# A change to a kernel

A Trainium2 kernel in Tile. Each change is traced through the code before it is run; then its result is given, and at the end why.

## The inputs

From the reference program:

~~~python
kernel_name = 'mk_gps_d2_gnn_r8_40cd40'
~~~

The reference program's inputs, by name, type and shape:

~~~text
x: float32 [1250, 512]
src: int32 [40000]
dst: int32 [40000]
edge_attr_8: float32 [40000, 8]
L0_gnn_Wq: float32 [512, 512]
L0_gnn_bq: float32 [512]
L0_gnn_Wk: float32 [512, 512]
L0_gnn_bk: float32 [512]
L0_gnn_Wv: float32 [512, 512]
L0_gnn_bv: float32 [512]
L0_gnn_Wo: float32 [512, 512]
L0_gnn_bo: float32 [512]
L0_gnn_ln_att_g: float32 [512]
L0_gnn_ln_att_b: float32 [512]
L0_gnn_ln_ff_g: float32 [512]
L0_gnn_ln_ff_b: float32 [512]
L0_gnn_W1: float32 [1024, 512]
L0_gnn_b1: float32 [1024]
L0_gnn_W2: float32 [512, 1024]
L0_gnn_b2: float32 [512]
L0_mix_Wq: float32 [512, 8, 64]
L0_mix_bq: float32 [8, 64]
L0_mix_Wk: float32 [512, 8, 64]
L0_mix_bk: float32 [8, 64]
L0_mix_Wv: float32 [512, 8, 64]
L0_mix_bv: float32 [8, 64]
L0_mix_Wo: float32 [8, 64, 512]
L0_mix_bo: float32 [512]
L0_mix_ln1_scale: float32 [512]
L0_mix_ln1_bias: float32 [512]
L0_mix_W1: float32 [512, 256]
L0_mix_b1: float32 [256]
L0_mix_W2: float32 [256, 512]
L0_mix_b2: float32 [512]
L0_mix_ln2_scale: float32 [512]
L0_mix_ln2_bias: float32 [512]
L0_ffn_ln_g: float32 [512]
L0_ffn_ln_b: float32 [512]
L0_ffn_Wq: float32 [512, 512]
L0_ffn_Wk: float32 [512, 512]
L0_ffn_Wv: float32 [512, 512]
L0_ffn_Wo: float32 [512, 512]
L0_ffn_qn_g: float32 [64]
L0_ffn_kn_g: float32 [64]
L0_ffn_gate_W: float32 [512, 8]
L0_ffn_gate_b: float32 [8]
L0_ffn_W1: float32 [8, 512, 256]
L0_ffn_b1: float32 [8, 256]
L0_ffn_W2: float32 [8, 256, 512]
L0_ffn_b2: float32 [8, 512]
L1_gnn_W_gcn: float32 [512, 512]
L1_gnn_b_gcn: float32 [512]
L1_gnn_W_dense: float32 [512, 512]
L1_gnn_b_dense: float32 [512]
L1_mix_w_qkv: float32 [1536, 512]
L1_mix_w_proj: float32 [512, 512]
L1_mix_b_proj: float32 [512]
L1_mix_w_q: float32 [8, 64]
L1_mix_w_k: float32 [8, 64]
L1_ffn_w_q: float32 [512, 512]
L1_ffn_keys: float32 [8, 256, 2, 32]
L1_ffn_weight_down_embed: float32 [8192, 512]
L1_ffn_weight_up_embed: float32 [8192, 512]
~~~

## The kernel

This version passes the check below. Parts that the changes do not touch are left out, as marked.

~~~python
import math
from contextlib import ExitStack
import numpy as np
import concourse.bass as bass
import concourse.tile as tile
from concourse import mybir
from concourse.masks import make_identity
from concourse._compat import with_exitstack
F32 = mybir.dt.float32
BF16 = mybir.dt.bfloat16
I32 = mybir.dt.int32
U32 = mybir.dt.uint32
AF = mybir.ActivationFunctionType
OP = mybir.AluOpType
# ... lines 15 to 18 left out
P = 128
N = 1250
NP = 1280
NT = NP // P
TAIL = N - (NT - 1) * P
C = 512
KC = C // P
# ... lines 26 to 41 left out
CHUNKS = ((0, 512), (512, 512), (1024, 256))
GROUPS = ((0, 4), (4, 4), (8, 2))
NEXP = 8
# ... lines 45 to 59 left out
def tile_gps_layers(ctx: ExitStack, tc: tile.TileContext, a, out):
    nc = tc.nc
    const = ctx.enter_context(tc.tile_pool(name="const", bufs=1))
# ... lines 63 to 69 left out
    def ps_tr(shape=(P, 512), name="tr"):
        return psum.tile(list(shape), F32, tag="tr", bufs=2, name=name)
    ident = const.tile([P, P], F32, name="ident")
# ... lines 73 to 78 left out
    spread = const.tile([H, KC, P], F32, name="spread")
# ... lines 80 to 96 left out
    def col(name, j=0, n=1, p0=0, p1=P):
        c0 = COLS[name][0] + j
        return cols[p0:p1, c0:c0 + n]
# ... lines 100 to 133 left out
    def transposed(dst, tiles, t, gain=None, shift=None):
        ps = ps_tr((P, KC, P))
        for c in range(KC):
            nc.tensor.transpose(ps[:, c, :], tiles[:, c * P:(c + 1) * P], ident)
        to = dst[:, :, t * P:(t + 1) * P]
# ... lines 139 to 147 left out
    def node_mm(ps, xT, t, w, n0=0, n1=C):
# ... lines 149 to 196 left out
    nc.vector.scalar_tensor_tensor(key, key, float(NP), dstf, op0=OP.mult, op1=OP.add)
# ... lines 198 to 205 left out
    for c0 in range(0, EC, P):
        cn = min(P, EC - c0)
        ps = ps_tr((P, P))
# ... lines 209 to 214 left out
    ps = ps_tr((P, P))
# ... lines 216 to 218 left out
    ps = ps_tr((P, P))
# ... lines 220 to 238 left out
    def scatter_edges():
# ... lines 240 to 266 left out
        def scatter(acc, cnt, c0, g, place):
            tot = pew.tile([P, B, CH], F32, name="tot", bufs=NB)
            nc.vector.tensor_reduce(tot[:, :g], acc[:, :g].rearrange("p c (t n) -> p c n t", t=3),
                                    axis=AX.X, op=OP.add)
# ... lines 271 to 276 left out
            for c in range(g):
# ... lines 278 to 284 left out
                cur.append(st)
            scattered.append(cur)
        even = None
        for c0 in range(0, EC, G):
# ... lines 289 to 302 left out
            if og:
# ... lines 304 to 313 left out
                nc.vector.tensor_reduce(cnt[:, :og], cnts[:, :3 if ng else 2, :og].rearrange("p k c -> p c k"),
                                        axis=AX.X, op=OP.add)
# ... lines 316 to 321 left out
    with tc.tile_pool(name="mix", bufs=1) as pm, tc.tile_pool(name="mixw", bufs=2) as pw:
# ... lines 323 to 331 left out
        xnT = pm.tile([P, KC, NP], F32, tag="a", name="xnT")
# ... lines 333 to 346 left out
        nc.vector.tensor_scalar_add(bqe, col("mix_bq", 0, 4), eps)
# ... lines 348 to 374 left out
        qpT = pm.tile([P, KC, NP], F32, tag="c", name="qpT")
        for c0, cn in CHUNKS:
# ... lines 377 to 387 left out
        hT = pm.tile([P, KC, NP], F32, tag="a", name="hT")
# ... lines 389 to 410 left out
        hid = pm.tile([P, 2, NP], F32, tag="c", name="hid")
        for c0, cn in CHUNKS:
            for m in range(2):
                ps = ps_mm()
                chan_mm(ps[:, :cn], w1, m, hT, c0, cn)
                nc.scalar.activation(hid[:, m, c0:c0 + cn], ps[:, :cn], AF.Relu, bias=col("mix_b1", m))
# ... lines 417 to 432 left out
    kT = pg.tile([P, KC, NP], F32, name="kT")
    va = pg.tile([P, NT, C], F32, name="gva")
    with tc.tile_pool(name="gqkv", bufs=2) as pq:
# ... lines 436 to 439 left out
        zT = pq.tile([P, KC, NP], F32, name="zT", bufs=1)
        for t in range(NT):
            z = pq.tile([P, C], F32, tag="z", name="z")
            norm(pq, z, xn[:, t, :], 1e-5, "lnz")
            transposed(zT, z, t, "att_g", "att_b")
# ... lines 445 to 447 left out
        for c0, cn in CHUNKS:
            for m in range(KC):
                ps = ps_mm()
                chan_mm(ps[:, :cn], wk, m, zT, c0, cn)
                nc.vector.tensor_scalar(kT[:, m, c0:c0 + cn], ps[:, :cn], col("gnn_bk", m), None, op0=OP.add)
                ps = ps_mm()
                chan_mm(ps[:, :cn], wq, m, zT, c0, cn)
                qs = pq.tile([P, 512], F32, tag="qs", name="qs", bufs=3)
                nc.scalar.activation(qs[:, :cn], ps[:, :cn], AF.Identity, bias=col("gnn_bq", m))
                nc.sync.dma_start(q_d[:, m, c0:c0 + cn], qs[:, :cn])
                pump(1)
        for t in range(NT):
            ps = ps_mm()
            node_mm(ps, zT, t, wv)
# ... lines 462 to 467 left out
        for m in range(KC):
# ... lines 469 to 471 left out
            nc.scalar.copy(qs, ps)
            nc.sync.dma_start(wgd_d[:, m, :], qs)
            pump(1)
        ps = ps_mm()
        mm(ps, [(col("gcn_b", c).to_broadcast([P, P]), wd[:, c, :]) for c in range(KC)])
# ... lines 477 to 481 left out
        nc.vector.tensor_tensor(bd, own_head, col("l1_wq", 0, 4)[:, :, None].to_broadcast([P, KC, H]), op=OP.mult)
        ps = ps_tr((P, KC, H))
        for m in range(KC):
            mm(ps[:, m, :], [(wqn[:, c, m * P:(m + 1) * P], bd[:, c, :]) for c in range(KC)])
        nc.scalar.copy(fold_q[:, :, :H], ps)
# ... lines 487 to 490 left out
    adj_v = adj[0:NKEY, :].rearrange("(s d) c -> s (d c)", d=NP)
    with (tc.tile_pool(name="gatt", bufs=1) as pa, tc.tile_pool(name="gattw", bufs=2) as pw,
          tc.tile_pool(name="gpsum", bufs=1, space=PSUM) as psum):
        tiles, scores, weights = {}, {}, {}
        def ps_one():
            return psum.tile([P, KC, P], F32, tag="one", bufs=2, name="one")
        def load_tile(t):
            sl = pw.tile([P, NP, CH], F32, tag="slab", name="slab")
# ... lines 499 to 503 left out
            tiles[t] = [sl, q]
        def count(t):
            cnt = pa.tile([P, NP], F32, name="cnt")
            nc.scalar.copy(cnt, tiles[t][0][:, :, H])
            nc.sync.dma_start(cnt_d[t * P:(t + 1) * P, :], cnt)
            nc.gpsimd.dma_start(deg_d, cnt, **({"accum_op": OP.add} if t else {}))
            none = pw.tile([P, NP], BF16, tag="none", name="none")
            tiles[t] += [none, pw.tile([P, H], F32, tag="den", name="den")]
            return cnt
        def mark(t, cnt):
            nc.vector.tensor_scalar(tiles[t][2], cnt, 0.0, -BIG, op0=OP.is_equal, op1=OP.mult)
        def score(t, m):
            q = tiles[t][1]
# ... lines 517 to 522 left out
        def maxima(t, m):
            none, sc, exs = tiles[t][2], scores.pop((t, m)), []
            low = pw.tile([P, 2], F32, tag="low", name="low")
            for e in range(2):
                ex = pw.tile([P, NP], F32, tag="ex", name="ex", bufs=6)
                nc.vector.tensor_tensor_reduce(
                    out=ex, in0=sc[e][:, :NP], in1=none, scale=-0.125, scalar=-LOWEST,
                    op0=OP.add, op1=OP.min, accum_out=low[:, e:e + 1])
                exs.append(ex)
# ... lines 532 to 537 left out
        def weigh(t, m):
            sl, den = tiles[t][0], tiles[t][3]
            exs = scores.pop((t, m))[0]
# ... lines 541 to 545 left out
        def turn(t, m, e):
            wT = pw.tile([P, NT, P], F32, tag="wT", name="wT", bufs=3)
            for d0, dn in GROUPS:
                ps = ps_one()
                for k in range(dn):
                    nc.tensor.transpose(ps[:, k, :], weights[t, m][e][:, (d0 + k) * P:(d0 + k + 1) * P], ident)
                nc.scalar.copy(wT[:, d0:d0 + dn, :], ps[:, :dn])
            weights[t, m][e] = wT
        def values(t, m):
            turned = weights.pop((t, m))
            av = ps_one()
            for d in range(NT):
                for e in range(2):
                    hd = 2 * m + e
                    nc.tensor.matmul(av[half(e), 0, :], lhsT=va[:, d, hd * D:(hd + 1) * D], rhs=turned[e][:, d, :],
                                     start=d == 0, stop=d == NT - 1)
            return av
        def keep(t, m, av):
            if m == 0:
                tiles[t].append(pw.tile([P, KC, P], F32, tag="attT", name="attT"))
            nc.scalar.copy(tiles[t][4][:, m, :], av[:, 0, :])
        def divisors(t):
            den = tiles[t][3]
            nc.vector.scalar_tensor_tensor(den, den, 0.0, den, op0=OP.is_equal, op1=OP.add)
            nc.vector.reciprocal(den, den)
            ps = ps_one()
            nc.tensor.transpose(ps[:H, 0, :], den, ident)
# ... lines 573 to 585 stand in the diff
        n = len(steps)
        def stage(i, back):
            return steps[i - back] if 0 <= i - back < n else None
        load_tile(0)
# ... lines 590 to 602 stand in the diff
                if nxt:
                    score(*nxt)
                if now:
                    exponentials(*now)
                    if now[1] == KC - 1 and now[0] + 1 < NT:
                        cnt = count(now[0] + 1)
                if turned:
                    keep(*turned, av)
                if last:
                    weigh(*last)
                    turn(*last, 0)
                if now and now[1] == KC - 1 and now[0] + 1 < NT:
                    mark(now[0] + 1, cnt)
# ... lines 616 to 622 stand in the diff
        return psum.tile(list(shape), F32, tag="acc", bufs=2, name=name)
    X = ctx.enter_context(tc.tile_pool(name="X", bufs=1)).tile([P, NT, C], F32, name="X")
    s_y = ctx.enter_context(ExitStack())
    yT = s_y.enter_context(tc.tile_pool(name="fy", bufs=1)).tile([P, KC, NP], F32, name="yT")
    s_fw = s_y.enter_context(ExitStack())
    pfw = s_fw.enter_context(tc.tile_pool(name="fw", bufs=1, side="right"))
    hmv = pfw.tile([P, NT, 2], F32, name="hmv")
    hr = pfw.tile([P, NT], F32, name="hr")
    def two_norms(pool, t0, t1):
        n = t1 - t0
        for t in range(t0, t1):
            st = pool.tile([P, 6], F32, tag="ln_st", name="lnast")
            nc.vector.bn_stats(st, X[:, t, :])
            nc.vector.bn_aggr(hmv[:, t, :], st)
        v = hmv[:, t0:t1, 1]
# ... lines 638 to 642 left out
        nc.vector.tensor_mul(hr[:, t0:t1], r1, r2)
    def node_norm(pool, t, x_t, eps, name):
# ... lines 645 to 651 left out
        nc.scalar.activation(s, w, AF.Sqrt)
        r = pool.tile([P, 2], F32, tag="nn_r", name=name + "r")
        nc.vector.reciprocal(r[:, 0:1], s)
        nc.vector.tensor_scalar(s, r[:, 0:1], r[:, 0:1], w, op0=OP.mult, op1=OP.mult)
        nc.vector.tensor_scalar(s, s, -0.5, 1.5, op0=OP.mult, op1=OP.add)
        nc.vector.tensor_scalar(r[:, 0:1], r[:, 0:1], s, None, op0=OP.mult)
# ... lines 658 to 663 stand in the diff
            attT = pw.tile([P, KC, P], F32, tag="attT", name="attT", bufs=5)
            nc.sync.dma_start(attT, att_d[:, :, t * P:(t + 1) * P])
            xb = pw.tile([P, C], F32, tag="xb", name="xb", bufs=5)
            nc.sync.dma_start(xb, xb_d[t * P:(t + 1) * P, :])
            inputs[t] = attT, xb
        def fetch_xm(t):
            inputs[t] = pw.tile([P, C], F32, tag="xm", name="xm")
            nc.sync.dma_start(inputs[t], xm_d[t * P:(t + 1) * P, :])
        def first_layer(c, m):
            c0, cn = CHUNKS[c]
            if m == 0:
                hTs[c] = pw.tile([P, 8, 512], F32, tag="hT", name="hT")
            ps = ps_mm()
            chan_mm(ps[:, :cn], w1, m, zT, c0, cn)
            nc.scalar.activation(hTs[c][:, m, :cn], ps[:, :cn], AF.Silu, bias=col("gnn_b1", m))
# ... lines 679 to 685 stand in the diff
                if t < NT:
                    attT, xb = inputs.pop(t)
                    ps = ps_mm()
                    node_mm(ps, attT, 0, wo)
                    nc.vector.tensor_tensor(X[:, t, :], ps, xb, op=OP.add)
                    if t + 5 < NT:
                        fetch(t + 5)
                    r = node_norm(pw, t, X[:, t, :], 1e-5, "lnf")
                    zs[t] = pw.tile([P, C], F32, tag="z", name="z", bufs=3)
                    nc.scalar.activation(zs[t], X[:, t, :], AF.Identity, scale=r[:, 0:1], bias=r[:, 1:2])
                if t == 3:
                    w2 = load_w(pf, "gnn_W2T", 8, C, tag="w2")
                if t > 1:
                    x = t - 2
                    z = zs.pop(x)
                    ps = ps_tr((P, KC, P))
                    for c in range(KC):
                        nc.tensor.transpose(ps[:, c, :], z[:, c * P:(c + 1) * P], ident)
                    to = zT[:, :, x * P:(x + 1) * P]
                    for c in range(KC):
                        if c % 2:
                            nc.scalar.activation(to[:, c, :], ps[:, c, :], AF.Identity, scale=col("ff_g", c),
                                                 bias=col("ff_b", c))
# ... lines 709 to 719 stand in the diff
                    if c + 1 < len(CHUNKS):
                        for m in range(8 * k // n, 8 * (k + 1) // n):
                            first_layer(c + 1, m)
                    ps = ps_mm()
                    node_mm(ps, hTs[c], k, w2)
                    nc.vector.tensor_tensor(X[:, t, :], ps, X[:, t, :], op=OP.add)
# ... lines 726 to 742 stand in the diff
    with (tc.tile_pool(name="fatt", bufs=1) as pf, tc.tile_pool(name="fattw", bufs=2) as pw,
          tc.tile_pool(name="fpsum", bufs=1, space=PSUM) as psum):
        wk, wq, wv, wo = fw
        gains = pf.tile([P, 2], F32, name="gains")
        for x, name in enumerate(("kn_g", "qn_g")):
            g0 = COLS[name][0]
# ... lines 749 to 753 left out
        nc.sync.dma_start(gw[:, :, :NEXP], a["L0_ffn_gate_W"].rearrange("(c p) o -> p c o", p=P))
        gb = rows_bc(pmw, a["L0_ffn_gate_b"], 1, NEXP, name="gb")
        eb2 = pmw.tile([P, C], F32, name="eb2", bufs=1)
        for j in range(P // HG):
            nc.sync.dma_start(eb2[j * HG:j * HG + NEXP, :], a["L0_ffn_b2"])
# ... lines 759 to 763 left out
        cmask = pf.tile([P, NP], BF16, name="cmask")
        nc.vector.memset(cmask, 0.0)
        nc.vector.tensor_scalar(cmask[:, NP - P:], diff, 0.0, -BIG, op0=OP.is_gt, op1=OP.mult)
        kT = pf.tile([P, KC, NP], F32, name="fkT")
        va = pf.tile([P, NT, C], F32, name="fva")
        prep, tiles, scores, weights = {}, {}, {}, {}
# ... lines 770 to 773 left out
        def hx(t):
            z = prep[t]["z"]
            ps = ps_one("hx")
            for c in range(KC):
                nc.tensor.transpose(ps[:, c, :], z[:, c * P:(c + 1) * P], ident)
            h = prep[t]["h"] = pw.tile([P, KC, P], F32, tag="h", name="h")
            for c in range(KC):
                if c < 2:
                    nc.scalar.activation(h[:, c, :], ps[:, c, :], AF.Identity, scale=col("hx_g", c),
                                         bias=col("hx_b", c))
                else:
                    nc.vector.tensor_scalar(h[:, c, :], ps[:, c, :], col("hx_g", c), col("hx_b", c),
# ... lines 786 to 790 left out
        def heads(t, x, w):
# ... lines 792 to 795 left out
            nc.scalar.copy(prep[t]["kq"][:, x], ps)
            nc.scalar.activation(prep[t]["sq"][:, x], prep[t]["kq"][:, x], AF.Square)
        def unit_sums(t):
            ss = prep[t]["ss"] = pw.tile([P, 2 * H], F32, tag="ss", name="ss")
            nc.vector.tensor_reduce(ss, prep[t]["sq"].rearrange("p x (h d) -> p (x h) d", h=H), axis=AX.X,
# ... lines 801 to 805 left out
        def unit_scales(t):
            w, s = prep[t].pop("ss"), prep[t].pop("root")
# ... lines 808 to 815 left out
        def turn_heads(t):
            qt = pw.tile([P, KC, P], F32, tag="qt", name="qt")
            kq = prep.pop(t)["kq"]
            for x, to in ((0, kT[:, :, t * P:(t + 1) * P]), (1, qt)):
                ps = ps_one("ut")
                for m in range(KC):
                    nc.tensor.transpose(ps[:, m, :], kq[:, x, m * P:(m + 1) * P], ident)
                nc.scalar.activation(to, ps, AF.Copy, scale=gains[:, x:x + 1])
            tiles[t] = {"q": qt}
        def blocks(t):
            return [(d0, min(512, (t + 1) * P - d0)) for d0 in range(0, (t + 1) * P, 512)]
        def score(t, m):
            scores[t, m] = []
            for d0, dn in blocks(t):
                sc = [flat(ps_one("sc")) for _ in range(2)]
                for e in range(2):
                    nc.tensor.matmul(sc[e][:, :dn], lhsT=tiles[t]["q"][half(e), m, :],
                                     rhs=kT[half(e), m, d0:d0 + dn], start=True, stop=True)
                scores[t, m].append(sc)
        def maxima(t, m):
            n = (t + 1) * P
            sc, nb = scores.pop((t, m)), len(blocks(t))
            if m == 0:
                tiles[t]["den"] = pw.tile([P, H], F32, tag="den", name="den")
            low = pw.tile([P, 2, 3], F32, tag="low", name="low")
            exs = [pw.tile([P, NP], F32, tag="ex", name="ex", bufs=4) for _ in range(2)]
            for k, (d0, dn) in enumerate(blocks(t)):
                for e in range(2):
                    nc.vector.tensor_tensor_reduce(
                        out=exs[e][:, d0:d0 + dn], in0=sc[k][e][:, :dn], in1=cmask[:, NP - n + d0:NP - n + d0 + dn],
                        scale=-0.125, scalar=-LOWEST, op0=OP.add, op1=OP.min, accum_out=low[:, e, k:k + 1])
            if nb > 1:
                least = pw.tile([P, 2], F32, tag="least", name="least")
                nc.vector.tensor_reduce(least, low[:, :, :nb], axis=AX.X, op=OP.min)
# ... lines 850 to 853 left out
        def exponentials(t, m):
            n = (t + 1) * P
            exs, low = scores.pop((t, m))
            for e in range(2):
                hd = 2 * m + e
                nc.scalar.activation(exs[e][:, :n], exs[e][:, :n], AF.Exp, bias=low[:, e:e + 1], scale=-1.0,
                                     accum_out=tiles[t]["den"][:, hd:hd + 1])
            weights[t, m] = exs
        def turn(t, m, e):
            wT = pw.tile([P, NT, P], F32, tag="wT", name="wT", bufs=3)
            for d0 in range(0, t + 1, 4):
                dn = min(4, t + 1 - d0)
                ps = ps_one()
                for k in range(dn):
                    nc.tensor.transpose(ps[:, k, :], weights[t, m][e][:, (d0 + k) * P:(d0 + k + 1) * P], ident)
                if e:
                    nc.vector.tensor_copy(wT[:, d0:d0 + dn, :], ps[:, :dn])
                else:
                    nc.scalar.copy(wT[:, d0:d0 + dn, :], ps[:, :dn])
            weights[t, m][e] = wT
        def values(t, m):
            turned = weights.pop((t, m))
            av = ps_one("av")
            for d in range(t + 1):
                for e in range(2):
                    hd = 2 * m + e
                    nc.tensor.matmul(av[half(e), 0, :], lhsT=va[:, d, hd * D:(hd + 1) * D], rhs=turned[e][:, d, :],
                                     start=d == 0, stop=d == t)
            if m == 0:
                tiles[t]["att"] = pw.tile([P, KC, P], F32, tag="attT", name="attT")
            nc.scalar.copy(tiles[t]["att"][:, m, :], av[:, 0, :])
        def divisors(t):
            den = tiles[t]["den"]
            nc.vector.reciprocal(den, den)
            ps = ps_one("den")
            nc.tensor.transpose(ps[:H, 0, :], den, ident)
            tiles[t]["rd"] = pw.tile([H, P], F32, tag="rd", name="rd")
            nc.scalar.copy(tiles[t]["rd"], ps[:H, 0, :])
        def divide(t):
            ps = ps_one("bc")
            for m in range(KC):
                nc.tensor.matmul(ps[:, m, :], lhsT=spread[:, m, :], rhs=tiles[t]["rd"], start=True, stop=True)
            bs = pf.tile([P, KC, P], F32, name="bs")
            nc.scalar.copy(bs, ps)
            nc.vector.tensor_tensor(tiles[t]["att"], tiles[t]["att"], bs, op=OP.mult)
        def output(t):
            ps = ps_one("y")
            for m in range(KC):
                chan_mm(ps[:, m, :], wo, m, tiles[t]["att"], 0, P)
            del tiles[t]
# ... lines 904 to 909 left out
        def normed(t):
            prep[t] = {"z": pw.tile([P, C], F32, tag="z", name="z")}
            nc.vector.tensor_scalar(prep[t]["z"], X[:, t, :], hmv[:, t, 0:1], hr[:, t:t + 1],
                                    op0=OP.subtract, op1=OP.mult)
        with tc.manual_schedule(engines={nc.tensor.engine, nc.vector.engine, nc.scalar.engine}):
            prep[0] = {"h": h0}
            for i in range(-6, len(steps) + 4):
                now, last, nxt = pair(i), pair(i - 1), pair(i + 1)
                due = [tile_at(i, j) for j in range(5)]
                if now:
                    maxima(*now)
                if due[3] is not None:
                    unit_sums(due[3])
                if last:
                    turn(*last, 0)
                if now:
                    exponentials(*now)
# ... lines 927 to 936 left out
                if due[3] is not None:
                    ps = projected(due[3], wv)
                    nc.scalar.copy(va[:, due[3], :], ps)
                if last:
                    turn(*last, 1)
                if due[3] is not None:
                    unit_scales(due[3])
                for k, f in ((2, divide), (3, output)):
# ... lines 945 to 949 left out
                if last:
                    values(*last)
                    if last[1] == KC - 1:
                        divisors(last[0])
# ... lines 954 to 964 left out
    pf = s_moe.enter_context(tc.tile_pool(name="moe", bufs=1))
    pw = s_moe.enter_context(tc.tile_pool(name="moew", bufs=2))
# ... lines 967 to 973 left out
    xT = pl.tile([P, KC, NP], F32, name="l1xT")
# ... lines 975 to 983 left out
    def add_loops(k):
        for x in range(2):
            own = adjT[k][:, 2 * k + x, x * P:(x + 1) * P]
            nc.gpsimd.tensor_tensor(own, own, ident, op=OP.add)
    degs = plt.tile([P, NP], F32, name="degs")
# ... lines 989 to 1002 left out
    gate = pf.tile([P, len(CHUNKS) * KC, HG], F32, name="gate")
    nc.gpsimd.memset(gate, 0.0)
    lgT = pf.tile([GR, 512], F32, name="lgT")
    nc.gpsimd.memset(lgT, 0.0)
    def gate_logits():
        ps = ps_big(name="lg")
# ... lines 1009 to 1012 left out
        for g, (c0, cn) in enumerate(CHUNKS):
            nc.scalar.copy(lgT[g * HG:(g + 1) * HG, :cn], ps[g * HG:(g + 1) * HG, :cn])
    def gates():
        ps = ps_tr((P, 4, GR))
        for j in range(4):
            nc.tensor.transpose(ps[:, j, :], lgT[:, j * P:(j + 1) * P], ident[:GR, :GR])
        own = gate[:, :, :NEXP]
        nc.vector.tensor_tensor(
            own.rearrange("p (g j) e -> p j g e", j=4), ps.rearrange("p j (g h) -> p j g h", h=HG)[:, :, :, :NEXP],
            gb[:, None, :, :].to_broadcast([P, 4, len(CHUNKS), NEXP]), op=OP.add)
        gr = pf.tile([P, len(CHUNKS) * KC], F32, name="gr")
        of_all = gr[:, :, None].to_broadcast([P, len(CHUNKS) * KC, NEXP])
        nc.vector.tensor_reduce(gr, own, axis=AX.X, op=OP.max)
        nc.vector.tensor_tensor(own, own, of_all, op=OP.subtract)
        nc.scalar.activation(own, own, AF.Exp)
        nc.vector.tensor_reduce(gr, own, axis=AX.X, op=OP.add)
        nc.vector.reciprocal(gr, gr)
        nc.vector.tensor_tensor(own, own, of_all, op=OP.mult)
    def outer_biases():
        for g, (c0, cn) in enumerate(CHUNKS):
            ps = ps_tr((P, P))
            nc.tensor.transpose(ps, gate[:, 4 * g:4 * g + 4, :].rearrange("p j h -> p (j h)"), ident)
            gT = pw.tile([P, P], F32, tag="gT", name="gT")
            nc.scalar.copy(gT, ps)
            pss = [ps_big() for _ in tiles_of(c0, cn)]
            for j in range(len(pss)):
                r = slice(j * HG, j * HG + NEXP)
                nc.tensor.matmul(pss[j], lhsT=gT[r, :], rhs=eb2[r, :], start=True, stop=True)
            for j, t in enumerate(tiles_of(c0, cn)):
                nc.vector.tensor_tensor(X[:, t, :], X[:, t, :], pss[j], op=OP.add)
    def hidden(e, c0, cn):
        w1 = experts[e][0]
        hT = pw.tile([P, 2, 512], F32, tag="hT", name="hT")
        for m in range(2):
            ps = ps_big()
            chan_mm(ps[:, :cn], w1, m, yT, c0, cn)
            nc.scalar.activation(hT[:, m, :cn], ps[:, :cn], AF.Gelu_apprx_tanh, bias=col("moe_b1", 2 * e + m))
        return hT
    def expert_out(e, hT, c0, t):
        ps = ps_big()
        node_mm(ps, hT, t - c0 // P, experts[e][1])
        nc.vector.scalar_tensor_tensor(X[:, t, :], ps, gate[:, t, e:e + 1], X[:, t, :], op0=OP.mult, op1=OP.add)
    def tiles_of(c0, cn):
        return range(c0 // P, (c0 + cn) // P)
    def degrees():
        ps = ps_tr((P, NT))
# ... lines 1059 to 1065 left out
        ps = ps_big(name="degr")
        for g, (c0, cn) in enumerate(CHUNKS):
            for t in tiles_of(c0, cn):
                nc.tensor.matmul(ps[g * HG:(g + 1) * HG, t * P - c0:(t + 1) * P - c0],
                                 lhsT=dcol[:, t:t + 1].to_broadcast([P, HG]), rhs=ident, start=True, stop=True)
        for g, (c0, cn) in enumerate(CHUNKS):
# ... lines 1072 to 1074 left out
    def chunk_stats(c0, t):
# ... lines 1076 to 1078 left out
        nc.vector.bn_stats(st, X[:, t, :])
        nc.vector.bn_aggr(chunk_mv[c0][:, t - c0 // P, :], st)
    def norm_chunk(c0, cn):
        n = cn // P
        mv = chunk_mv.pop(c0)
# ... lines 1084 to 1086 left out
        nc.vector.scalar_tensor_tensor(b[:, :n], mv[:, :n, 0], -1.0, r, op0=OP.mult, op1=OP.mult)
        for k, t in enumerate(tiles_of(c0, cn)):
            nc.scalar.activation(xs[:, t, :], X[:, t, :], AF.Identity, scale=r[:, k:k + 1], bias=b[:, k:k + 1])
    def turn_chunk(c0, cn):
        for t in tiles_of(c0, cn):
            ps = ps_tr((P, KC, P))
            for c in range(KC):
# ... lines 1094 to 1110 stand in the diff
            nc.tensor.matmul(ps[c * HG:(c + 1) * HG, :], lhsT=v[:, c, :], rhs=w[:, c, :], start=True, stop=True)
        part = plt.tile([P, C], F32, tag="part", name="part")
        nc.scalar.copy(part, ps)
        ps = ps_tr((P, KC, H))
        for m in range(KC):
            nc.tensor.matmul(ps[:, m, :], lhsT=part[:, m * P:(m + 1) * P], rhs=to_head, start=True, stop=True)
        return ps
    class Pooling:
# ... lines 1119 to 1123 left out
        def logits(self):
# ... lines 1125 to 1130 left out
            last = len(CHUNKS) - 1
            for p, n in ((slice(0, last * HG), 512), (slice(last * HG, (last + 1) * HG), N - CHUNKS[last][0])):
                nc.vector.tensor_tensor(lg[p, :n], ps[p, :n], drow[p, :n], op=OP.mult)
            nc.vector.tensor_reduce(ms[:, 0:1], lg, axis=AX.X, op=OP.max, negate=True)
            nc.scalar.activation(lg, lg, AF.Exp, bias=ms[:, 0:1], accum_out=ms[:, 1:2])
        def turn(self):
            n = len(CHUNKS) * HG
            ps = ps_tr((P, 4, n))
            for j in range(4):
                nc.tensor.transpose(ps[:, j, :], self.lg[:, j * P:(j + 1) * P], ident[:n, :n])
# ... lines 1141 to 1145 left out
            ps = ps_tr((1, 2, n))
            for k in range(2):
                nc.tensor.transpose(ps[0:1, k, :], self.ms[:, k:k + 1], ident[:n, :n])
# ... lines 1149 to 1153 left out
            nc.vector.tensor_reduce(one, low, axis=AX.X, op=OP.min)
            nc.vector.tensor_tensor(f, one[:, :, None].to_broadcast([1, HG, len(CHUNKS)]), low, op=OP.subtract)
            nc.scalar.activation(f, f, AF.Exp)
            nc.vector.tensor_tensor(s, s, f, op=OP.mult)
            nc.vector.tensor_reduce(one, s, axis=AX.X, op=OP.add)
# ... lines 1159 to 1171 left out
        def shares(self):
            n = len(CHUNKS) * HG
            ps = ps_tr((P, 1))
# ... lines 1175 to 1180 left out
        def turn_means(self):
            n = len(CHUNKS) * HG
            ps = ps_tr((P, KC, H))
            for c in range(KC):
                nc.tensor.matmul(ps[:, c, :], lhsT=self.xp[:, c * P:(c + 1) * P], rhs=to_head[:n, :], start=True, stop=True)
            nc.scalar.copy(padded[0][:, :, :H], ps)
# ... lines 1187 to 1192 left out
    def conv_out(t, ps):
        outs[t] = ps
        x = t % 2
        for c in range(KC):
            nc.tensor.matmul(ps, lhsT=agT[t // 2][:, c, x * P:(x + 1) * P], rhs=wgd[:, c, :], start=c == 0, stop=False)
# ... lines 1198 to 1200 left out
    def add_out(t):
        nc.vector.scalar_tensor_tensor(X[:, t, :], outs.pop(t), dcol[:, t:t + 1], X[:, t, :], op0=OP.mult, op1=OP.add)
# ... lines 1203 to 1205 left out
    parts = [(e, c) for e in range(NEXP) for c in CHUNKS]
    hT = {0: hidden(0, *CHUNKS[0])}
    gate_logits()
    for i, (e, (c0, cn)) in enumerate(parts):
        if i + 1 < len(parts):
            hT[i + 1] = hidden(parts[i + 1][0], *parts[i + 1][1])
# ... lines 1212 to 1223 stand in the diff
        elif c0 == CHUNKS[-1][0] and e + 2 < NEXP:
            experts[e + 2] = load_expert(e + 2)
        if i == 3 * NEXP // 2:
            degrees()
            add_loops(0)
            add_loops(1)
# ... lines 1230 to 1232 left out
    pp = ctx.enter_context(tc.tile_pool(name="peer", bufs=1))
    wgd = pp.tile([P, KC, C], F32, name="wgd")
    nc.sync.dma_start(wgd, wgd_d)
    aggregate(0, 0, 0, 8)
    aggregate(0, 1, 0, 8)
    turn_chunk(*CHUNKS[2])
    pool_q, pool_k = Pooling(fold_q, wqt, "poolq"), Pooling(padded[2], wkt, "poolk")
    def add_biases(*ts):
        for t in ts:
            nc.vector.tensor_tensor(X[:, t, :], X[:, t, :], bsum, op=OP.add)
    pool_q.logits()
    aggregate(0, 0, 8)
    aggregate(0, 1, 8)
    aggregate(0, 2)
    pool_q.turn()
    aggregate(0, 3, 0, 5)
# ... lines 1249 to 1251 left out
    aggregate(0, 3, 5)
    load_adjacency(2)
    pool_q.turn_means()
    aggregate(1, 0, 0, 2)
    g = pool_q.project()
    nc.vector.tensor_tensor(padded[1][:, :, :H], g, col("l1_wk", 0, 4)[:, :, None].to_broadcast([P, KC, H]),
                            op=OP.mult)
    aggregate(1, 0, 2, 4)
    ps = matvec(wkn, padded[1])
    nc.scalar.copy(padded[2][:, :, :H], ps)
    aggregate(1, 0, 4, 6)
    pool_k.logits()
    aggregate(1, 0, 6)
    aggregate(1, 1)
# ... lines 1266 to 1272 left out
    aggregate(1, 2, 0, 2)
    g = pool_k.project()
    gk = plt.tile([P, KC], F32, name="gk")
    nc.vector.tensor_reduce(gk, g, axis=AX.X, op=OP.add)
# ... lines 1277 to 1281 left out
    aggregate(1, 2, 2, 6)
    for m in range(KC):
        ps = ps_big()
        mm(ps, [(wvn[:, c, m * P:(m + 1) * P], wpt[:, c, :]) for c in range(KC)])
        nc.vector.tensor_tensor(wqt[:, m, :], ps, wqt[:, m, :], op=OP.add)
    aggregate(1, 2, 6)
# ... lines 1288 to 1291 left out
    pw = ctx.enter_context(tc.tile_pool(name="peerw", bufs=2))
    wq = load_w(pp, "L1_ffn_w_q", KC, C, tag="wq")
    keys = pp.tile([P, 2, 2, NKEYS], F32, name="keys")
# ... lines 1295 to 1298 left out
    down = load_w(pp, "peer_down", KC, NKEYS, tag="down")
    up = load_w(pp, "peer_up", 2, C, tag="up")
    qscale = float(1.0 / np.sqrt(1.0 + 1e-5))
    work = [{} for _ in range(NT)]
    def stats(t):
        st = pw.tile([P, 6], F32, tag="pst", name="pst")
        nc.vector.bn_stats(st, X[:, t, :])
        mv = pw.tile([P, 2], F32, tag="pmv", name="pmv")
        nc.vector.bn_aggr(mv, st)
        w = pw.tile([P, 1], F32, tag="pw", name="pw")
        nc.vector.tensor_scalar_add(w, mv[:, 1:2], 1e-5)
        s = pw.tile([P, 1], F32, tag="ps", name="ps")
        nc.scalar.activation(s, w, AF.Sqrt)
        work[t]["norm"] = mv, w, s
    def normed(t):
        mv, w, s = work[t].pop("norm")
# ... lines 1315 to 1321 left out
        nc.scalar.activation(z, X[:, t, :], AF.Identity, scale=r[:, 0:1], bias=r[:, 1:2])
    def turn_norm(t):
        z = work[t].pop("z")
        ps = ps_tr((P, KC, P))
        for c in range(KC):
            nc.tensor.transpose(ps[:, c, :], z[:, c * P:(c + 1) * P], ident)
        zT = work[t]["zT"] = pw.tile([P, KC, P], F32, tag="zT", name="zT", bufs=1)
        nc.scalar.copy(zT, ps)
    def queries(t):
        zT = work[t].pop("zT")
        ps = ps_big((P, KC, P))
        for m in range(KC):
            chan_mm(ps[:, m, :], wq, m, zT, 0, P)
        qT = work[t]["qT"] = pw.tile([P, KC, P], F32, tag="qT", name="qT", bufs=1)
        nc.scalar.activation(qT, ps, AF.Copy, scale=qscale)
    def key_scores(t):
        qT = work[t]["qT"]
        work[t]["sim"] = []
        for i in range(2):
# ... lines 1341 to 1344 left out
            for k in range(2):
                nc.scalar.copy(sim[:, 2 * k:2 * k + 2, :], pss[k])
            work[t]["sim"].append(sim)
    def inner(t):
        qT = work[t].pop("qT")
        ps = ps_tr((P, NKEYS), name="act")
# ... lines 1351 to 1353 left out
    def choose(t, between):
# ... lines 1355 to 1357 left out
        sims = work[t].pop("sim")
        def second(hd):
            nc.vector.max_index(ix[:, hd, 8:16], v[:, hd, 8:16], rests[hd])
        for hd in range(H):
            s = sims[hd // 4][:, hd % 4, :]
            rest = pw.tile([P, NKEYS], F32, tag="rest", name="rest", bufs=3)
            rests.append(rest)
# ... lines 1365 to 1376 left out
    def sums(t):
        v, ix = work[t].pop("v"), work[t].pop("ix")
# ... lines 1379 to 1397 left out
    def take_out(t):
        sc, top = work[t]["sc"], work[t]["top"]
        for h0 in range(0, H, 2):
            for step in range(3):
                for hd in (h0, h0 + 1):
# ... lines 1403 to 1411 left out
    def softmax_sums(t):
        dt = work[t].pop("dt")
        den = work[t]["den"] = pw.tile([P, H], F32, tag="den", name="den")
        nc.vector.tensor_reduce(den, dt, axis=AX.X, op=OP.add)
        nc.vector.reciprocal(den, den)
    def rest_exponentials(t):
        sc, nm = work[t]["sc"], work[t].pop("nm")
        for hd in range(H):
            nc.scalar.activation(sc[:, hd], sc[:, hd], AF.Exp, bias=nm[:, hd:hd + 1])
    def weights(t):
        sc, ex, den, g = (work[t].pop(k) for k in ("sc", "ex", "den", "g"))
        nc.gpsimd.tensor_tensor(ex, ex, sc, op=OP.subtract)
# ... lines 1424 to 1428 left out
    def turned(x):
        ps = ps_tr((P, 2, P))
        for c in range(2):
            nc.tensor.transpose(ps[:, c, :], x[:, c * P:(c + 1) * P], ident)
        return ps
    def turn_weights(t):
        ps = turned(work[t].pop("w"))
        wT = work[t]["wT"] = pw.tile([P, 2, P], F32, tag="wT", name="wT")
        nc.scalar.copy(wT, ps)
    def output(t, late=False):
        ps = ps_big(name="up")
        node_mm(ps, work[t].pop("wT"), 0, up)
        o = pw.tile([P, C], F32, tag="o", name="o")
        if late:
            nc.vector.tensor_tensor(o, ps, X[:, t, :], op=OP.add)
        else:
            nc.scalar.copy(o, ps)
            nc.gpsimd.tensor_tensor(o, o, X[:, t, :], op=OP.add)
        n = TAIL if t == NT - 1 else P
        nc.sync.dma_start(out[t * P:t * P + n, :], o[:n])
    def last_weights(t):
        sc, ex, den = (work[t].pop(k) for k in ("sc", "ex", "den"))
        ps = ps_tr((P, 2, P), name="wsum")
        for hd in range(H):
            nc.vector.scalar_tensor_tensor(ex[:, hd], sc[:, hd], LOWEST, ex[:, hd], op0=OP.is_equal, op1=OP.mult)
            dg = pw.tile([P, P], F32, tag="dg", name="dg", bufs=2)
            nc.scalar.activation(dg, ident, AF.Copy, scale=den[:, hd:hd + 1])
            for c in range(2):
# ... lines 1457 to 1464 stand in the diff
            att_out(t)
            ready.append(t)
        return f
    def loaded(k):
        return lambda: load_adjacency(k)
    def looped(k):
# ... lines 1471 to 1478 stand in the diff
    normed(0)
    aggregate(1, 3, 0, 4)
    turn_norm(0)
    add_out(1)
    stats(1)
    aggregate(1, 3, 4, 6)
    normed(1)
    queries(0)
    turn_norm(1)
    key_scores(0)
    inner(0)
    queries(1)
    aggregate(1, 3, 6)
    key_scores(1)
    inner(1)
    rest_of(2)()
    rest_of(3)()
    ready.clear()
    for i in range(NT + 1):
        nxt, cur, prv, bk, old = (t if 0 <= t < NT else None for t in (i + 1, i, i - 1, i - 2, i - 3))
        if i < 2:
            choose(cur, {4: lambda: (add_out(2), stats(2)), 6: lambda: normed(2)} if i else {})
            sums(cur)
            if i:
                turn_norm(nxt)
                add_out(3)
        elif nxt is not None:
            stats(nxt)
# ... lines 1507 to 1512 stand in the diff
        if bk is not None:
            softmax_sums(bk)
        if nxt is not None and i > 1:
            normed(nxt)
        if prv is not None:
            exponentials(prv)
# ... lines 1519 to 1533 left out
        for f in moved.get(i, []) + behind.get(i, []):
# ... lines 1535 to 1537 left out
        if ready:
            add_out(ready.pop(0))
# ... lines 1540 to 1542 left out
    ps = turned(work[t].pop("g"))
    wT = work[t]["wT"] = pw.tile([P, 2, P], F32, tag="wT", name="wT")
    nc.scalar.copy(wT, ps)
# ... lines 1546 to 1549 left out
    output(t, late=True)
    output(t - 1, late=True)
def laid_out(i):
# ... lines 1553 to 1560 left out
    cols = {
# ... lines 1562 to 1565 left out
        "gnn_b1": chan(i["L0_gnn_b1"]), "hx_g": chan(i["L0_ffn_ln_g"]), "hx_b": chan(i["L0_ffn_ln_b"]),
# ... lines 1567 to 1571 left out
    a = {
# ... lines 1573 to 1587 left out
        "L0_ffn_gate_b": np.asarray(i["L0_ffn_gate_b"]).reshape(1, NEXP),
# ... lines 1589 to 1610 left out
~~~

## The check

Each version is built for the chip and then run in the instruction-level simulator with its race detector on. The run must end, and the outputs must be finite and agree with the reference within bounds. A version can fail by a data race, a semaphore race, a deadlock, NaN or inf, wrong values, a read of memory that it has not written, or a refusal by the build. The simulator fills memory that was never written with NaN and refuses most reads of bytes that still belong to an earlier tile. Tile gives a tile its slot at its first write; tiles of one tag take their slots in the order in which the code first writes them, while other ready work may be reordered; a deadlock over slots is found when the kernel is built. The race detector takes semaphore waits and drains, with what follows from them, as order. Queue order serves between TensorE's matmuls and transposes, except in the row-tile case below; on another engine it does not order a compute instruction's write after an earlier compute instruction's read, whatever the distance. It also counts as data races, when nothing orders them, two engines on one PSUM bank and 32-partition quadrant, reads included; two matmuls from different row tiles of one tiling mode into one bank and quadrant; and two Pool instructions in which different Q7 cores both read or both write the same 16 partitions, the cores being counted from each operand's start partition. A wait on an engine's compute instruction covers its earlier compute instructions. Most reads of SBUF or PSUM bytes last written under another tensor's name are refused, padding included.

## Change 1, to the kernel above

~~~diff
--- before.py
+++ after.py
@@ -573,13 +573,15 @@
             rd = pw.tile([H, P], F32, tag="rd", name="rd")
             nc.scalar.copy(rd, ps[:H, 0, :])
             tiles[t].append(rd)
-        def finish(t):
-            attT, rd = tiles.pop(t)[4:]
+        def spread_divisors(t):
             ps = ps_one()
             for m in range(KC):
-                nc.tensor.matmul(ps[:, m, :], lhsT=spread[:, m, :], rhs=rd, start=True, stop=True)
+                nc.tensor.matmul(ps[:, m, :], lhsT=spread[:, m, :], rhs=tiles[t][5], start=True, stop=True)
             bs = pa.tile([P, KC, P], F32, name="bs")
             nc.scalar.copy(bs, ps)
+            tiles[t].append(bs)
+        def divide(t):
+            attT, rd, bs = tiles.pop(t)[4:]
             nc.vector.tensor_tensor(attT, attT, bs, op=OP.mult)
             nc.sync.dma_start(att_d[:, :, t * P:(t + 1) * P], attT)
         steps = [(t, m) for t in range(NT) for m in range(KC)]
@@ -590,13 +592,15 @@
         with tc.manual_schedule(engines={nc.tensor.engine, nc.vector.engine, nc.scalar.engine}):
             mark(0, count(0))
             score(*steps[0])
-            for i in range(n + 3):
-                now, last, turned, gone = (stage(i, b) for b in range(4))
+            for i in range(n + 4):
+                now, last, turned, gone, done = (stage(i, b) for b in range(5))
                 nxt = stage(i, -1)
                 if now:
                     maxima(*now)
                     if now[1] == 0 and now[0] + 1 < NT:
                         load_tile(now[0] + 1)
+                if done and done[1] == KC - 1:
+                    divide(done[0])
                 if turned:
                     turn(*turned, 1)
                     av = values(*turned)
@@ -616,7 +620,7 @@
                 if last and last[1] == KC - 1:
                     divisors(last[0])
                 if gone and gone[1] == KC - 1:
-                    finish(gone[0])
+                    spread_divisors(gone[0])
     s_gkv.close()
     psum = s_psum.enter_context(tc.tile_pool(name="psum2", bufs=1, space=PSUM))
     def ps_acc(shape=(P, 512), name="acc"):
@@ -658,6 +662,7 @@
         nc.vector.tensor_scalar(r[:, 1:2], mv[:, 0:1], r[:, 0:1], -1.0, op0=OP.mult, op1=OP.mult)
         return r
     with tc.tile_pool(name="gff", bufs=1) as pf, tc.tile_pool(name="gffw", bufs=2) as pw:
+        zT = pf.tile([P, KC, NP], F32, name="zT2")
         wo = load_w(pf, "gnn_WoT", KC, C)
         inputs, zs = {}, {}
         def fetch(t):
@@ -679,7 +684,6 @@
         for t in range(5):
             fetch(t)
         w1 = load_w(pf, "gnn_W1T", KC, 1024, tag="w1")
-        zT = pf.tile([P, KC, NP], F32, name="zT2")
         hTs, early = {}, {}
         with tc.manual_schedule(engines={nc.tensor.engine, nc.vector.engine, nc.scalar.engine}):
             for t in range(NT + 2):
@@ -709,11 +713,12 @@
                         else:
                             nc.vector.tensor_scalar(to[:, c, :], ps[:, c, :], col("ff_g", c), col("ff_b", c),
                                                     op0=OP.mult, op1=OP.add)
+                if t >= NT - 2:
+                    for m in range(2 * (t - NT + 2), 2 * (t - NT + 3)):
+                        first_layer(0, m)
             fw = [load_w(pfw, f"L0_ffn_W{x}", KC, C, tag="fw" + x) for x in "kqvo"]
             fetch_xm(0)
             fetch_xm(1)
-            for m in range(8):
-                first_layer(0, m)
             for c, (c0, cn) in enumerate(CHUNKS):
                 n = cn // P
                 for k, t in enumerate(range(c0 // P, c0 // P + n)):
@@ -726,17 +731,19 @@
                     nc.vector.tensor_tensor(X[:, t, :], X[:, t, :], inputs.pop(t), op=OP.add)
                     if t + 2 < NT:
                         fetch_xm(t + 2)
-                if c == 1:
-                    z = pw.tile([P, C], F32, tag="z", name="z", bufs=3)
-                    nc.vector.tensor_scalar(z, X[:, 0, :], hmv[:, 0, 0:1], hr[:, 0:1], op0=OP.subtract, op1=OP.mult)
+                    if t == 4:
+                        z = pw.tile([P, C], F32, tag="z", name="z", bufs=3)
+                        nc.vector.tensor_scalar(z, X[:, 0, :], hmv[:, 0, 0:1], hr[:, 0:1], op0=OP.subtract,
+                                                op1=OP.mult)
+                    if t == 6:
+                        h0 = pfw.tile([P, KC, P], F32, name="h0")
+                        ps = ps_tr((P, KC, P))
+                        for m in range(KC):
+                            nc.tensor.transpose(ps[:, m, :], z[:, m * P:(m + 1) * P], ident)
+                        for m in range(KC):
+                            nc.vector.tensor_scalar(h0[:, m, :], ps[:, m, :], col("hx_g", m), col("hx_b", m),
+                                                    op0=OP.mult, op1=OP.add)
                 two_norms(pw, c0 // P, (c0 + cn) // P)
-                if c == 1:
-                    h0 = pfw.tile([P, KC, P], F32, name="h0")
-                    ps = ps_tr((P, KC, P))
-                    for k in range(KC):
-                        nc.tensor.transpose(ps[:, k, :], z[:, k * P:(k + 1) * P], ident)
-                        nc.vector.tensor_scalar(h0[:, k, :], ps[:, k, :], col("hx_g", k), col("hx_b", k),
-                                                op0=OP.mult, op1=OP.add)
     s_psum.close()
     s_mw = ctx.enter_context(ExitStack())
     pmw = s_mw.enter_context(tc.tile_pool(name="moe0", bufs=2))
@@ -1094,17 +1101,22 @@
                 nc.tensor.transpose(ps[:, c, :], xs[:, t, c * P:(c + 1) * P], ident)
             nc.scalar.copy(xT[:, :, t * P:(t + 1) * P], ps)
             nc.scalar.activation(xs[:, t, :], xs[:, t, :], AF.Copy, scale=dsq[:, t:t + 1])
-    agT = {}
-    def aggregate(k, m, t0=0, t1=NT):
+    agT, copies = {}, []
+    def aggregate(k, m, t0=0, t1=NT, late=False):
+        def copy():
+            if k not in agT:
+                agT[k] = pp.tile([P, KC, 2 * P], F32, tag="agT", name="agT", bufs=2)
+            nc.scalar.copy(agT[k][:, m, :], agT.pop((k, m)))
         if t0 == 0:
             agT[k, m] = ps_big((P, 2 * P), name="ag")
         ps = agT[k, m]
         for t in range(t0, t1):
             nc.tensor.matmul(ps, lhsT=xs[:, t, m * P:(m + 1) * P], rhs=adjT[k][:, t, :], start=t == 0, stop=t == NT - 1)
         if t1 == NT:
-            if k not in agT:
-                agT[k] = pp.tile([P, KC, 2 * P], F32, tag="agT", name="agT", bufs=2)
-            nc.scalar.copy(agT[k][:, m, :], agT.pop((k, m)))
+            if late:
+                copies.append(copy)
+            else:
+                copy()
     def matvec(w, v):
         ps = ps_big(name="vec")
         for c in range(KC):
@@ -1212,12 +1224,12 @@
         if i == 0:
             gates()
             outer_biases()
-        if e == NEXP - 1 and c0:
-            turn_chunk(*parts[i - 1][1])
         for t in tiles_of(c0, cn):
             expert_out(e, hT[i], c0, t)
             if e == NEXP - 1:
                 chunk_stats(c0, t)
+                if c0 and t == c0 // P + 1:
+                    turn_chunk(*parts[i - 1][1])
         del hT[i]
         if e == NEXP - 1:
             norm_chunk(c0, cn)
@@ -1457,8 +1469,8 @@
                 nc.tensor.matmul(ps[:, c, :], lhsT=ex[:, hd, c * P:(c + 1) * P], rhs=dg,
                                  start=hd == 0 and c == 0, stop=hd == H - 1, skip_group_check=True)
         nc.vector.tensor_tensor(work[t]["wT"], work[t]["wT"], ps, op=OP.mult)
-    def beside(k, m):
-        return lambda: aggregate(k, m)
+    def beside(k, m, late=False):
+        return lambda: aggregate(k, m, late=late)
     def rest_of(t):
         def f():
             conv_out(t, ps_big(name="conv"))
@@ -1471,8 +1483,9 @@
         return lambda: add_loops(k)
     ahead = {2: [beside(2, 2), beside(2, 3)], 3: [beside(3, 0)], 4: [beside(3, 3), rest_of(6)],
              5: [beside(4, 0), beside(4, 1)], 6: [rest_of(8)]}
-    behind = {1: [beside(2, 0), beside(2, 1)], 2: [rest_of(4), rest_of(5)], 3: [beside(3, 1), beside(3, 2)],
-              4: [rest_of(7)], 5: [beside(4, 2), beside(4, 3)], 6: [rest_of(9)]}
+    behind = {1: [beside(2, 0, True), beside(2, 1, True)], 2: [rest_of(4), rest_of(5)],
+              3: [beside(3, 1, True), beside(3, 2, True)], 4: [rest_of(7)],
+              5: [beside(4, 2, True), beside(4, 3, True)], 6: [rest_of(9)]}
     moved = {1: [looped(2), loaded(3)], 2: [looped(3), loaded(4)], 4: [looped(4)]}
     ready = []
     stats(0)
@@ -1507,6 +1520,8 @@
         if bk is not None:
             top_exponentials(bk)
             rest_exponentials(bk)
+        while copies:
+            copies.pop(0)()
         if prv is not None:
             for hd in range(H):
                 largest(prv, hd)
~~~

### Trace

1. The hunks in order.
   - `finish` splits into `spread_divisors` (matmuls into a `one` bank, scalar copy to `bs`, append) and `divide` (vector multiply into `attT`, DMA to `att_d`).
   - The loop runs to `n + 4`, with `done = stage(i, 4)`; `divide` goes after `maxima`, `spread_divisors` where `finish` stood.
   - `zT2` moves to the head of pool `gff`.
   - `first_layer(0, m)` moves into the node loop for `t >= NT - 2`.
   - `z` and `h0` move to `t == 4` and `t == 6` of the second loop.
   - `aggregate` gains `late`, queueing its PSUM evacuation in `copies`.
   - `turn_chunk` moves behind the second expert output of a chunk.
   - `beside` gains `late`; six aggregates use it; `while copies` drains them.

2. Do the list indices of `tiles[t]` hold? `load_tile` gives `[sl, q]`, `count` adds `none` and `den` (2, 3), `keep` with m = 0 adds `attT` (4), `divisors` adds `rd` (5), `spread_divisors` adds `bs` (6). Trips for tile 0: `keep(0,0)` at i = 2, `divisors(0)` at i = 4, `keep(0,3)` at i = 5, `spread_divisors(0)` at i = 6, `divide(0)` at i = 7. `tiles[t][5]` is `rd`, and `tiles.pop(t)[4:]` has exactly three items. Tile 4 gives 18, 20, 21, 22, 23. Tile 9 gives `spread_divisors` at 42 and `divide` at 43. `range(44)` ends at 43, and `stage(43, 4)` is `steps[39]` = (9, 3). No tile is left undivided.

3. Can a held slot block the manual order? `bs` has one slot in `gatt`: written at 4t+6, read at 4t+7, written again at 4t+10. `attT` has two slots in `gattw`: tile t's is first written at 4t+2 and its DMA is issued at 4t+7; tile t+2 asks at 4t+10. `rd` is written at 4t+4 and last read at 4t+6; tile t+2 writes at 4t+12. Every release stands earlier in the written order. The `one` banks are taken in the old order, since `divide` uses no PSUM. Its multiply on VectorE has SBUF operands of equal shape [128, 4, 128], legal there. `bs` crosses from ScalarE to VectorE and the DMA reads `attT` after the multiply; these are tracked tile accesses, so Tile sets the waits.

4. Is `zT2` still bound and written before use? It is assigned in the same `with`, before `first_layer` is called. Its size is 4*1280*4 = 20480 bytes as before, so only the layout changes. `hTs` is assigned before the node loop.

5. `first_layer(0, m)`: t = 8 gives m = 0, 1; t = 9 gives 2, 3; t = 10 gives 4, 5; t = 11 gives 6, 7. All eight occur once. It reads `zT[:, :, 0:512]`, tiles 0 to 3, written at t = 2..5. At t = 8 the block above writes x = 6, columns 768..895, disjoint. `hTs[0]` is made at m = 0 and takes the first of two `hT` slots; `hTs[1]` takes the other at c = 0, and `hTs[2]` waits for chunk 0's `node_mm` reads, all written before chunk 1. Each `ps_mm` tile is evacuated immediately after its matmuls in written order, so no extra bank stays held across calls.

6. Are the inputs of the earlier `z` complete? `t == 4` is c = 1, k = 0. `two_norms(pw, 0, 4)` ran at the end of c = 0, so `hmv[:, 0, :]` and `hr[:, 0:1]` are written, and `X[:, 0, :]` received its last addition at t = 0. The `z` tag has three slots; the node loop's last z tile is popped and transposed at t = 11. The read at `t == 6` follows. `t` reaches 4 and 6 once each, and `h0` is defined before its use as `prep[0]`.

7. The inner loops now use `m`, leaving `k` and `c` intact. Four [128,128] fp32 transposes fill 2048 bytes, one bank. As the Trainium skill page on PSUM states, a `first_mm` clears bits, not data, so earlier transposed columns stay. VectorE reads the bank after all four; that same-bank pair is serialised by Tile. The later `two_norms(4, 8)` writes other columns of `hmv` and `hr`.

8. `turn_chunk`: in chunk 1, tiles 4..7, the trigger is t = 5 and turns chunk 0; in chunk 2, tiles 8 and 9, it is t = 9 and turns chunk 1. `norm_chunk` of the previous chunk ran at the end of its part. The first `aggregate(0, 0, 0, 8)` reads `xs` tiles 0..7 after both turns, hence scaled by `dsq`; chunk 2 is turned afterwards as before. `degrees()` ran at i = 12, long before i = 22.

9. Does `late` lose or misroute a copy? The closure holds its own `k`, `m`. Behind i = 1, entries (2,0), (2,1) queue; at i = 2 they drain. Behind 3 drains at 4, behind 5 at 6. The drain is unconditional on each trip. The readers are `conv_out(4)` and `(5)` in `behind[2]`, `conv_out(6)` in `ahead[4]`, `conv_out(7)` in `behind[4]`, `conv_out(8)` in `ahead[6]`, `conv_out(9)` in `behind[6]`. The behind loop stands after the drain. The line that calls `ahead` is left out, in 1519-1533, below the drain in order (the lines from 1507 to 1518 are all printed). So every block of `agT[k]` is written before its reader.

10. Who allocates `agT[k]`? Whichever copy comes first does, and the dictionary test makes it one tile. With two slots, `agT[2]` takes that of `agT[0]`, whose readers `conv_out(0)`, `(1)` stand before; `agT[3]` needs `conv_out(2)`, `(3)`, issued before the loop; `agT[4]` at i = 5 needs `conv_out(4)`, `(5)` of i = 2.

11. Can banks of `ps_big` run out? The late tiles hold two. `outs` holds up to one beside them: 5 at i = 3, 7 at i = 5, each released by `add_out` in that trip. That is three. The slot count is left out, but `outer_biases` opens four `ps_big` tiles together for a 512-wide chunk, so four is likely. From the top of the next trip to the drain only `stats` and exponentials run, which ask for no bank. What 1535-1537 and 1540-1542 ask for is not printed; with four slots one tile would still fit.

12. Could a late copy read a bank another matmul writes? The tile is live until its copy, so its bank is not given away, and ScalarE's read follows the `stop` matmul through a tracked dependency.

13. Weighing: indices, slot lifetimes, loop ends and data order close. The riskiest new access is the delayed read of `agT.pop((k, m))`, closed by `while copies` ahead of each consumer, with a remainder of doubt over unprinted PSUM users. The forecast is that the version passes.

Verdict before the run: it passes the check (chance of passing: 86 in 100).

### Result

The version passed the check. It also gave the right result on a Trainium2 chip.

## Why change 1 passed

A near version read memory that it had not written, or went out of bounds:

~~~text
RuntimeError: Attempt to read data for sbuf tensor agT_15656 (id: 2500) accessed memory that's potentially conflicting with
  - agT_14999 (line 1113, id: 2412)
~~~

From that version to this one:

~~~diff
--- before.py
+++ after.py
@@ -1102,6 +1102,10 @@
             nc.scalar.copy(xT[:, :, t * P:(t + 1) * P], ps)
             nc.scalar.activation(xs[:, t, :], xs[:, t, :], AF.Copy, scale=dsq[:, t:t + 1])
-    agT, copies, late_copies = {}, [], []
-    def aggregate(k, m, t0=0, t1=NT):
+    agT, copies = {}, []
+    def aggregate(k, m, t0=0, t1=NT, late=False):
+        def copy():
+            if k not in agT:
+                agT[k] = pp.tile([P, KC, 2 * P], F32, tag="agT", name="agT", bufs=2)
+            nc.scalar.copy(agT[k][:, m, :], agT.pop((k, m)))
         if t0 == 0:
             agT[k, m] = ps_big((P, 2 * P), name="ag")
@@ -1110,9 +1114,8 @@
             nc.tensor.matmul(ps, lhsT=xs[:, t, m * P:(m + 1) * P], rhs=adjT[k][:, t, :], start=t == 0, stop=t == NT - 1)
         if t1 == NT:
-            if k not in agT:
-                agT[k] = pp.tile([P, KC, 2 * P], F32, tag="agT", name="agT", bufs=2)
-            copies.append(lambda: nc.scalar.copy(agT[k][:, m, :], agT.pop((k, m))))
-            if not late_copies:
-                copies.pop()()
+            if late:
+                copies.append(copy)
+            else:
+                copy()
     def matvec(w, v):
         ps = ps_big(name="vec")
@@ -1467,6 +1470,6 @@
                                  start=hd == 0 and c == 0, stop=hd == H - 1, skip_group_check=True)
         nc.vector.tensor_tensor(work[t]["wT"], work[t]["wT"], ps, op=OP.mult)
-    def beside(k, m):
-        return lambda: aggregate(k, m)
+    def beside(k, m, late=False):
+        return lambda: aggregate(k, m, late=late)
     def rest_of(t):
         def f():
@@ -1481,6 +1484,7 @@
     ahead = {2: [beside(2, 2), beside(2, 3)], 3: [beside(3, 0)], 4: [beside(3, 3), rest_of(6)],
              5: [beside(4, 0), beside(4, 1)], 6: [rest_of(8)]}
-    behind = {1: [beside(2, 0), beside(2, 1)], 2: [rest_of(4), rest_of(5)], 3: [beside(3, 1), beside(3, 2)],
-              4: [rest_of(7)], 5: [beside(4, 2), beside(4, 3)], 6: [rest_of(9)]}
+    behind = {1: [beside(2, 0, True), beside(2, 1, True)], 2: [rest_of(4), rest_of(5)],
+              3: [beside(3, 1, True), beside(3, 2, True)], 4: [rest_of(7)],
+              5: [beside(4, 2, True), beside(4, 3, True)], 6: [rest_of(9)]}
     moved = {1: [looped(2), loaded(3)], 2: [looped(3), loaded(4)], 4: [looped(4)]}
     ready = []
@@ -1504,5 +1508,4 @@
     rest_of(3)()
     ready.clear()
-    late_copies.append(True)
     for i in range(NT + 1):
         nxt, cur, prv, bk, old = (t if 0 <= t < NT else None for t in (i + 1, i, i - 1, i - 2, i - 3))
~~~

The easiest place to break is a delayed copy into `agT[k]` that falls behind its reader. `conv_out` reads all four blocks, `agT[t // 2][:, c, ...]`. In this version only the blocks named in `behind` with `True` are queued: (2,0), (2,1), (3,1), (3,2), (4,2) and (4,3). `while copies: copies.pop(0)()` empties the queue in the next trip, before that trip's `behind` entries. Blocks from `ahead` go through `else: copy()` at once, so `rest_of(4)`, `rest_of(6)` and `rest_of(8)` find every block written.

The near version set `late_copies.append(True)` before the loop, so every aggregate in the loop was queued. In trip 2, (2,0) and (2,1) were drained. Then `beside(2, 2)` and `beside(2, 3)` were queued, and `rest_of(4)` read blocks 2 and 3 before their copies. Those bytes still belonged to the earlier tile of the two-slot tag. The message names `agT_15656` against `agT_14999`; that these are `agT[2]` and `agT[0]` is likely, since the names carry no `k`. The same order would recur in trip 4, where `beside(3, 3)` stands before `rest_of(6)` (not run).

The deciding rule comes from the check: most reads of bytes that still belong to an earlier tile are refused. The message shows it applied.

The trace in hindsight. Step 9 decided it: it set each queued block's drain against its `conv_out` reader. It rested on an inference about the unprinted call of `ahead`, placed after the drain. It did not state that `ahead` blocks read in the same trip, such as (2,2) and (2,3), must not be delayed past that reader, which is what the near version shows. Step 10 took the readers `conv_out(0)` and `conv_out(1)` from left-out lines, and step 11 left unprinted PSUM users open. The pass settles slots, banks and order; the chip run gave the right result as well.

To carry over. When PSUM evacuations are queued for later, list for each block the trip in which its copy is drained and the first reader of the whole tile, and check that a block produced in the same trip as its reader is copied at once or drained before that reader.
